# Graph-attention kernel: earlier start of the on-chip column gathers, with the section length, window prefetch distance and SBUF buffers resized to make room

A Trainium2 kernel in Tile, reviewed for correctness before it was run.

## The reference

~~~python
import numpy as np
import jax
import jax.numpy as jnp
def _softmax(x, axis=-1):
    return jax.nn.softmax(x, axis=axis)
def _gelu(x):
    return jax.nn.gelu(x, approximate=True)
def _silu(x):
    return jax.nn.silu(x)
def _sigmoid(x):
    return jax.nn.sigmoid(x)
def _layernorm(x, axis=-1, eps=1e-05):
    m = jnp.mean(x, axis=axis, keepdims=True)
    v = jnp.var(x, axis=axis, keepdims=True)
    return (x - m) / jnp.sqrt(v + eps)
def _scatter_add(tgt, idx, src, axis=0):
    return tgt.at[idx].add(src)
def _segment_sum(src, seg, n):
    return jax.ops.segment_sum(src, seg, n)
kernel_name = 'mk_gnn_resnorm_d1_gnn_r8_36cd62'
def setup_inputs(seed: int=0):
    np.random.seed(seed)
    _w = jnp.asarray
    def _rec_inputs():
        import jax
        import jax.numpy as jnp
        _gk = jax.random.key(seed)
        x = -0.000202 + 1 * jax.random.normal(jax.random.fold_in(_gk, 1), (12500, 128), jnp.float32)
        _s = jax.random.randint(jax.random.fold_in(_gk, 2), (100000,), 0, 12500, jnp.int32)
        _d = jax.random.randint(jax.random.fold_in(_gk, 3), (100000,), 0, 12500, jnp.int32)
        _loop = jnp.arange(12500, dtype=jnp.int32)
        src = jnp.concatenate([_s, _d, _loop])
        dst = jnp.concatenate([_d, _s, _loop])
        _o = jnp.argsort(dst, stable=True)
        src = src[_o]
        dst = dst[_o]
        edge_attr_128 = -4.21973e-05 + 0.999841 * jax.random.normal(jax.random.fold_in(_gk, 11), (212500, 128), jnp.float32)
        return (x, src, dst, edge_attr_128)
    x, src, dst, edge_attr_128 = _rec_inputs()
    def _L0_gnn_setup():
        import jax, jax.numpy as jnp
        import numpy as np
        NUM_HEADS = 8
        BN_EPS = 1e-05
        ATTN_EPS = 1e-06
        key = jax.random.key(seed)
        N, E, D = (6250, 75000, 128)
        ks = jax.random.split(key, 7)
        s = 1.0 / np.sqrt(D).astype(np.float32)
        return {'x': jax.random.normal(ks[0], (N, D), jnp.float32), 'edge_attr': jax.random.normal(ks[1], (E, D), jnp.float32), 'WQ': jax.random.normal(ks[2], (D, D), jnp.float32) * s, 'WK': jax.random.normal(ks[3], (D, D), jnp.float32) * s, 'WV': jax.random.normal(ks[4], (D, D), jnp.float32) * s, 'WE': jax.random.normal(ks[5], (D, D), jnp.float32) * s, 'bn_gamma': jnp.ones((D,), jnp.float32), 'bn_beta': jnp.zeros((D,), jnp.float32), 'edge_index': jax.random.randint(ks[6], (2, E), 0, N, dtype=jnp.int32)}
    _L0_gnn_all = _L0_gnn_setup()
    _L0_gnn_in = {k: v for k, v in _L0_gnn_all.items() if k in ('WQ', 'WK', 'WV', 'WE', 'bn_gamma', 'bn_beta')}
    del _L0_gnn_all
    return {'x': x, 'src': src, 'dst': dst, 'edge_attr_128': edge_attr_128, 'L0_gnn_WQ': _L0_gnn_in['WQ'], 'L0_gnn_WK': _L0_gnn_in['WK'], 'L0_gnn_WV': _L0_gnn_in['WV'], 'L0_gnn_WE': _L0_gnn_in['WE'], 'L0_gnn_bn_gamma': _L0_gnn_in['bn_gamma'], 'L0_gnn_bn_beta': _L0_gnn_in['bn_beta']}
def reference(x, src, dst, edge_attr_128, L0_gnn_WQ, L0_gnn_WK, L0_gnn_WV, L0_gnn_WE, L0_gnn_bn_gamma, L0_gnn_bn_beta):
    import jax
    import jax.numpy as jnp
    def _L0_gnn_ref(x, edge_attr, WQ, WK, WV, WE, bn_gamma, bn_beta, edge_index):
        import jax, jax.numpy as jnp
        import numpy as np
        NUM_HEADS = 8
        BN_EPS = 1e-05
        ATTN_EPS = 1e-06
        N, D = x.shape
        H = NUM_HEADS
        dh = D // H
        Q = (x @ WQ).reshape(N, H, dh)
        K = (x @ WK).reshape(N, H, dh)
        V = (x @ WV).reshape(N, H, dh)
        Eh = (edge_attr @ WE).reshape(-1, H, dh)
        src, dst = (edge_index[0], edge_index[1])
        score = K[src] * Q[dst] / jnp.sqrt(jnp.float32(dh)) * Eh
        score = jnp.exp(jnp.clip(score.sum(-1, keepdims=True), -5.0, 5.0))
        msg = V[src] * score
        wV = jax.ops.segment_sum(msg, dst, num_segments=N)
        Z = jax.ops.segment_sum(score, dst, num_segments=N)
        h_attn = (wV / (Z + ATTN_EPS)).reshape(N, D)
        h = x + h_attn
        mean = h.mean(axis=0)
        var = jnp.mean((h - mean) ** 2, axis=0)
        return (h - mean) * jax.lax.rsqrt(var + BN_EPS) * bn_gamma + bn_beta
    edge_index = jnp.stack([src, dst])
    x = _layernorm(x + _L0_gnn_ref(x, edge_attr_128, L0_gnn_WQ, L0_gnn_WK, L0_gnn_WV, L0_gnn_WE, L0_gnn_bn_gamma, L0_gnn_bn_beta, edge_index), axis=-1)
    return x
_drawn_inputs = setup_inputs
def setup_inputs(seed=0):
    import zlib
    import numpy as np
    out = dict(_drawn_inputs(seed))
    spreads = {'L0_gnn_bn_gamma': (1.0, 0.2), 'L0_gnn_bn_beta': (0.0, 0.1)}
    factors = {}
    for name, (base, spread) in spreads.items():
        noise = np.random.default_rng([zlib.crc32(name.encode()), seed]).standard_normal(out[name].shape)
        drawn = base * np.exp(spread * noise) if base else spread * noise
        out[name] = jnp.asarray(drawn.astype(out[name].dtype))
    for name, factor in factors.items():
        out[name] = (out[name] * factor).astype(out[name].dtype)
    return out
~~~

## The kernel before

This version passed the check below.

Parts that the change does not touch are left out, as marked.

~~~python
from contextlib import ExitStack
import concourse.bass as bass
import concourse.tile as tile
from concourse import mybir
from concourse.bass import ds
from concourse._compat import with_exitstack
F32 = mybir.dt.float32
BF16 = mybir.dt.bfloat16
U8 = mybir.dt.uint8
I32 = mybir.dt.int32
AF = mybir.ActivationFunctionType
OP = mybir.AluOpType
AX = mybir.AxisListType
ET = mybir.EngineType
P = 128
H = 8
DH = 16
W = P + H
G = 12
U = 6
B = 4
WN = 64
CH = 512
NSLOT = 5
NX = 6
EARLY = 3
RUN = 32
ROWS = P
LATE = 6
RQ = 4
SEC = RUN * U
RING = 1024
MARGIN = 64
PAD = 2 * MARGIN + WN
COLS = 108
LOAD = 12
V_LOAD = 12
ROOM = 16
R_PITCH = 32
PITCH = 144
FIRST_COL = 6
COL_LAG = 3
EXP_AT = 3
WINDOW_AT = 5
SP_ROWS = 24
FIRST_ROW = 6
ROW_LAG = 2
NSEM = 6
V_COLS = 54
V_PITCH = 80
HX = 19584
FULL_BANKS = [("ps_e", (0, 1, 2, 3), "eeee"), ("ps_e", (4, 5, 6, 7), "qqee"), ("ps_e", (8, 9, 10, 11), "eeqq"),
              ("ps_e", (4, 5, 10, 11), "eeee"), ("ps_q", (0, 1, 2, 3), "qqqq"), ("ps_q", (6, 7, 8, 9), "qqqq")]
RX = 78688
LAST = [3, 2]
def plan(N, T):
    n, r = divmod(T - sum(LAST), U)
    sizes = [U] * n + [r] * (r > 0) + list(LAST)
    assert n > 1 and len(sizes) % 2 == 0
    starts = [sum(sizes[:g]) for g in range(len(sizes))]
    cuts = list(range(0, N - 64, CH)) + [N - 64, N]
    due = {}
    at = [t * N // T for t in starts]
    low = [max(0, a - MARGIN) for a in at]
    high = [min(N, a + MARGIN) for a in at]
    for j, c in enumerate(cuts[1:]):
        need = (c + (64 if c < N - CH else 24)) * T
        g = next((g for g, t in enumerate(starts) if t * N >= need), None)
        if g is not None:
            due.setdefault(g, []).append(j)
            low[g] = max(low[g], c)
    shift = [a // RING * RING - PAD + RING * wraps(a, b) for a, b in zip(low, high)]
    return sizes, starts, cuts, due, [float(a) for a in low + high + shift]
def wraps(low, high):
    return high + WN > (low // RING + 1) * RING
def col_plan(sizes):
    full = sizes.count(U) // 2
    groups, end = [], P
    while FIRST_COL + -(-end // COLS) - 1 + COL_LAG < full:
        groups.append(max(NX, FIRST_COL + -(-end // COLS) - 1 + COL_LAG))
        end += P
    assert sorted(set(groups)) == groups
# ... lines 83 to 95 left out
def v_plan(sizes):
    full, used = sizes.count(U) // 2, set(row_plan(sizes))
    tiles, at, end = [], [], P
    while True:
        m = FIRST_COL + -(-end // V_COLS)
        g = m + COL_LAG - 1
        while g in used:
# ... lines 103 to 131 left out
):
    nc = tc.nc
    N, D = out.shape
    T = src.shape[1]
    NW = dstb.shape[1]
    usizes, ustarts, cuts, due, bounds = plan(N, T)
    NG = NW // 2
    sizes = [usizes[2 * g] + usizes[2 * g + 1] for g in range(NG)]
    starts = [ustarts[2 * g] for g in range(NG)]
    NCH = len(cuts) - 1
    assert D == P and NW == len(usizes)
    PSUM = {"ps_e": 4, "ps_q": 2}
    ctx.enter_context(tc.manual_schedule())
    consts = ctx.enter_context(tc.tile_pool(name="consts", bufs=1))
    dram = ctx.enter_context(tc.tile_pool(name="dram", bufs=1, space=bass.MemoryType.DRAM))
    rows = ctx.enter_context(tc.tile_pool(name="rows", bufs=1))
    lps = ExitStack()
    pps = ExitStack()
    psp = pps.enter_context(tc.tile_pool(name="psum", bufs=1, space=bass.MemoryType.PSUM))
    wp = lps.enter_context(tc.tile_pool(name="work", bufs=2))
    tps = ExitStack()
    tab = tps.enter_context(tc.tile_pool(name="table", bufs=1))
    late = []
    kvd = dram.tile([N, 2 * P], F32, name="kvd")
    full = usizes.count(U) // 2
    hT = dram.tile([P, N], F32, name="hT")
    assert usizes[:2 * full] == [U] * (2 * full)
    relT = dram.tile([2, full * U, P], U8, name="relT")
    rel_end = dram.tile([T - full * G, P], U8, name="rel_end")
    small_ps = psp.tile([P, 4 * P], F32, name="ps_m", bufs=1)
    sum_ps = psp.tile([P, 4 * P], F32, name="ps_a", bufs=1)
# ... lines 163 to 167 left out
    SRC, REL = {}, {}
    def section(names, s, of):
        n = min(SEC, T - s * SEC)
        t = wp.tile([P, SEC], I32, name=names, bufs=2)
# ... lines 172 to 177 left out
    def part(secs, e, n):
        a = e % SEC
        assert a + n <= SEC
        return secs[e // SEC][:, a:a + n]
    load_section(0)
    nc.scalar.dma_start(SRC[0][:, :nxg * G], src[:, :nxg * G])
    w_kv = consts.tile([P, 2 * P], F32, name="w_kv")
    nc.sync.dma_start(w_kv[:, :P], wk)
    nc.sync.dma_start(w_kv[:, P:], wv)
    col_ids = consts.tile([P, 2 * PITCH], I32, name="col_ids")
    v_ids = consts.tile([P, 2 * V_PITCH], I32, name="v_ids")
    row_ids = consts.tile([P, 2 * R_PITCH], I32, name="row_ids")
    hx = consts.tile([P, N + P], F32, name="hx")
    hx8 = hx.bitcast(U8)
    loaded = [0]
    def load_xT(upto):
        while loaded[0] < min(upto, N):
            c = loaded[0]
            n = min(512 if c < 1024 else 1024, N - c)
            nc.sync.dma_start(hx[:, c:c + n], xT[:, c:c + n])
            loaded[0] += n
    load_xT(1024)
    base_i = consts.tile([P, NW], I32, name="base_i")
    base_at = consts.tile([1, NW], I32, name="base_at")
    w_q = consts.tile([P, P], F32, name="w_q")
    w_e = consts.tile([P, P], F32, name="w_e")
    gb = consts.tile([P, 2], F32, name="gb")
    def load_rest():
        nc.scalar.dma_start(base_i, bass.AP(tensor=dstb.tensor, offset=dstb.offset, ap=[[0, P], [1, NW]]))
        nc.scalar.dma_start(REL[0], dst[:, :SEC])
        nc.scalar.dma_start(w_q, wq)
        nc.scalar.dma_start(w_e, we)
        nc.scalar.dma_start(SRC[0][:, nxg * G:], src[:, nxg * G:SEC])
    def load_last():
        for j in (0, 1):
            fill_ring(j)
        load_col_ids()
        load_section(1)
        nc.sync.dma_start(gb[:, 0:1], gamma)
        nc.sync.dma_start(gb[:, 1:2], beta)
    def xt_tile():
        if late:
            return late[0].tile([P, 4, P], F32, name="xtl", bufs=1)
        return tab.tile([P, 4, P], F32, name="xt", bufs=2)
    io_i = xt_tile().bitcast(I32)[:, 0, :]
    nc.gpsimd.iota(io_i, pattern=[[1, P]], base=0, channel_multiplier=0)
    pi_i = consts.tile([P, 1], I32, name="pi_i")
    nc.gpsimd.iota(pi_i, pattern=[[0, 1]], base=0, channel_multiplier=1)
    nc.vector.tensor_copy(iota_ps, io_i)
    piota = consts.tile([P, 1], F32, name="piota")
    nc.vector.tensor_copy(piota, pi_i)
    ident = consts.tile([P, P], F32, name="ident")
    nc.vector.tensor_scalar(ident, iota_ps, piota, None, op0=OP.is_equal)
    wiota = consts.tile([P, 1], F32, name="wiota")
    nc.vector.tensor_copy(wiota[:WN], piota[:WN])
    nc.vector.tensor_scalar(wiota[WN:], piota[WN:], float(-WN), None, op0=OP.add)
    cent = consts.tile([P, P], F32, name="cent")
    nc.vector.tensor_scalar(cent, ident, -1.0 / P, None, op0=OP.add)
    ones = consts.tile([P, 1], F32, name="ones")
    nc.vector.memset(ones, 1.0)
    eps = consts.tile([P, 1], F32, name="eps")
    nc.vector.memset(eps, 1e-5)
    nc.vector.memset(hx[:, N:], 0.0)
    stats = consts.tile([P, NCH, 6], F32, name="stats")
    KV, XG, SLOT, PAIR = {}, {}, {}, {}
# ... lines 243 to 246 left out
    def slot(i):
        return rows.tile([P, 2 * G * P], F32, name=f"slot{i}")
    first = slot(NSLOT).rearrange("p (h c d) -> p h c d", c=B, d=2 * P)
    def table_tile(q):
        return first[:, q % 6] if q % 6 < 3 else tab.tile([P, B, 2 * P], F32, name="t", bufs=3)
# ... lines 252 to 262 left out
    BY = {}
# ... lines 264 to 270 left out
    def pace(step):
        if queued:
            f, *a = queued.pop(0)
            tc.add_manual_dep(f(*a).ins, step.ins.name,
# ... lines 275 to 286 left out
    XV = {}
    nc.vector.memset(row_ids, 0)
    rows_in = [tc.alloc_semaphore(f"rows_in{i}") for i in range(NSEM)]
    kvb = kvd.bitcast(U8).rearrange("n d -> (n d)")
    BY_ROW = {}
    XC = {}
    nc.vector.memset(col_ids, 0)
    def load_ids(to, n, first, total, batch=ROOM):
        two = to.rearrange("p (k n) -> p k n", k=2)
        m, rest = divmod(total, 2 * n)
        for p, j, k, c, w in ((0, 0, m, 2, n), (m, 0, 1, 1, min(rest, n)), (m, 1, 1, 1, rest - n)):
            for b, a in enumerate(range(0, w, batch)):
                u = min(batch, w - a)
                if k:
# ... lines 301 to 310 left out
            nc.vector.tensor_scalar(ids, ids, 4, HX, op0=OP.mult, op1=OP.add)
    def whole_words(at, start, last):
        return at.with_bounds(min_val=start, max_val=start + 4 * last, guaranteed_mod_val=0, out_of_modulus=4)
    def load_at(engine, ids, q, pitch, k, n, of):
        at, n = q % 2 * pitch + k * ROOM, min(of, n - k * of)
        _, offs = nc.values_load_multi_w_load_instructions(
            ids[q // 2:q // 2 + 1, at:at + n], engines=(engine,), min_val=HX,
            max_val=HX + 4 * (N - 1), skip_runtime_bounds_check_because="node ids")
        return [o.with_bounds(min_val=HX, max_val=HX + 4 * (N - 1), guaranteed_mod_val=0, out_of_modulus=4)
                for o in offs]
    def column(at):
        return hx8[:, ds(at - HX, 4)].bitcast(F32)
    OFFV = {}
    def load_v(g, k):
        q = g - FIRST_COL
        if 0 <= q < -(-tot_v // V_COLS):
            OFFV[g, k] = load_at(ET.DVE, v_ids, q, V_PITCH, k, V_COLS, V_LOAD)
    def fetch_v(g, k, a=0, n=V_LOAD):
        offs = OFFV.get((g, k), ())[a:a + n]
        for r, off in zip(range((g - FIRST_COL) * V_COLS + k * V_LOAD + a, tot_v), offs):
            t = r // P
            if t not in XV:
                XV[t] = late[0].tile([P, P], F32, name="xv", bufs=2)
            nc.vector.tensor_copy(XV[t][:, r % P:r % P + 1], column(off))
    OFFS = {}
    def load_cols(g, k):
        q = g - FIRST_COL
        if 0 <= q < -(-tot // COLS):
            OFFS[g, k] = load_at(ET.Activation, col_ids, q, PITCH, k, COLS, LOAD)
    def fetch_cols(g, k):
        for r, off in zip(range((g - FIRST_COL) * COLS + k * LOAD, tot), OFFS.get((g, k), ())):
            t = col_tiles[r // P]
            if t not in XC:
                XC[t] = late[0].tile([P, P], F32, name="xc", bufs=3)
            nc.scalar.activation(XC[t][:, r % P:r % P + 1], column(off), AF.Copy)
    def col_tile(g):
        q = (g - FIRST_COL) * COLS
        return col_tiles[q // P - 1] if 0 < q // P <= len(col_tiles) and q % P < COLS else None
    def fetch_rows(g):
        q = g - FIRST_ROW
        if not 0 <= q < -(-tot_rows // SP_ROWS):
            return
        for b, c in enumerate(range(0, SP_ROWS, LOAD)):
            at, n = q % 2 * R_PITCH + b * ROOM, min(LOAD, SP_ROWS - c)
            _, offs = nc.values_load_multi_w_load_instructions(
                row_ids[q // 2:q // 2 + 1, at:at + n], engines=(ET.SP,), min_val=0,
                max_val=(N - 1) * 8 * P, skip_runtime_bounds_check_because="node ids")
            fetch_some(range(q * SP_ROWS + c, tot_rows), offs)
    def fetch_some(rs, offs):
        for r, off in zip(rs, offs):
            k = r // P
            if r % P == 0:
                BY_ROW[k] = late[0].tile([P, 2 * P], F32, name="byrow", bufs=2)
            d = nc.sync.dma_start(BY_ROW[k][r % P:r % P + 1, :].bitcast(U8), kvb[ds(off, 8 * P)].unsqueeze(0))
            d.then_inc(rows_in[k % NSEM], 16)
            tc.no_tile_sem_insts.add(d.ins.name)
# ... lines 367 to 374 left out
    PAIRS = {}
    def cols_mm(g, v=False):
        t = XV[v_at.index(g)] if v and g in v_at else XC[col_tile(g)] if not v and col_tile(g) is not None else None
        if t is not None:
            PAIRS[g, v] = psp.tile([P, 4, P], F32, name="ps_e", bufs=PSUM["ps_e"]).rearrange("p a b -> p (a b)")[:, :2 * P]
# ... lines 380 to 411 left out
    def wide():
        t = psp.tile([P, 4, P], F32, name="ps_q", bufs=2) if turn[0] % 2 else turned()
        return t.rearrange("p (a b) d -> p a (b d)", b=2)
    def turned():
        return psp.tile([P, 4, P], F32, name="ps_e", bufs=PSUM["ps_e"])
    XT = {}
# ... lines 418 to 423 left out
    def project(g, a, ps_kv, act=None):
        for c in (0, 2):
            ps = ps_kv()
            for j in (0, 1):
                nc.tensor.matmul(ps[:, j, :], XT[g, a][:, c + j, :], w_kv, start=True, stop=True)
            evac(KV[g](a + c, a + c + 2, 0, 2 * P), ps, act)
        if a == G - B and (g % 2 or g == nxg - 1):
            free.append(PAIR[g // 2])
            load_kv()
    def within(f, g):
        return f(g) if 0 <= g < NG else None
    runs = []
    for w, k in enumerate(usizes):
        if runs and runs[-1][2] == k and runs[-1][1] - runs[-1][0] < RUN:
            runs[-1][1] = w + 1
        else:
            runs.append([w, w + 1, k])
    def rel(e, n):
        return part(REL, e, n).bitcast(F32)
    def vw(r, as_int=False):
        a = part(REL, ustarts[r[0]], (r[1] - r[0]) * r[2])
        return (a if as_int else a.bitcast(F32)).rearrange("p (g k) -> p g k", k=r[2])
    def bc(a, r):
        return a[:, r[0]:r[1], None].to_broadcast([P, r[1] - r[0], r[2]])
    base_f = consts.tile([P, NW], F32, name="base_f")
    lim = consts.tile([P, NW], F32, name="lim")
    keep = consts.tile([P, NG], F32, name="keep")
    carry = consts.tile([P, NG], F32, name="carry")
    bad = consts.tile([P, len(runs) + 1], F32, name="bad")
    low, high, shift = (bounds[k * NW:(k + 1) * NW] for k in range(3))
    ring = consts.tile([P, 2 * PAD + RING], F32, name="ring")
    ring_i = consts.tile([1, NW], I32, name="ring_i")
    ring8 = ring.bitcast(U8)
    def in_ring(c, n):
        return ring[:, PAD + c % RING:PAD + c % RING + n]
    def fill_ring(j):
        c, n = j * CH, min(CH, N - j * CH)
        nc.sync.dma_start(in_ring(c, n), xT[:, c:c + n])
    def keep_h(j):
        if j < NY - 2:
            nc.sync.dma_start(hT[:, j * CH:(j + 1) * CH], in_ring(j * CH, CH))
            fill_ring(j + 2)
    def locate_ring():
        def line(k):
            t = xt_tile().rearrange("p a b -> p (a b)")[0:1, :NW]
            if k < 3:
                nc.sync.dma_start(t, thr[:, k * NW:(k + 1) * NW])
            return t
        assert NW <= 4 * P
        at, by = line(0), line(1)
        nc.vector.tensor_tensor(at, at, base_f[0:1, :], op=OP.max)
        nc.vector.tensor_tensor(at, at, by, op=OP.min)
        by = line(2)
        nc.vector.tensor_tensor(ring_i, at, by, op=OP.subtract)
        nc.vector.tensor_scalar(ring_i, ring_i, 4, RX, op0=OP.mult, op1=OP.add)
        nc.vector.tensor_tensor(at, at, base_f[0:1, :], op=OP.not_equal)
        nc.vector.memset(bad[:, len(runs):], 0.0)
        nc.vector.tensor_reduce(bad[0:1, len(runs):], at, axis=AX.X, op=OP.add)
    def locate():
        nc.vector.tensor_copy(base_f, base_i)
        nc.vector.tensor_scalar(base_at, base_i[0:1, :], 4, HX, op0=OP.mult, op1=OP.add)
        nc.vector.tensor_sub(lim[:, :NW - 1], base_f[:, 1:], base_f[:, :NW - 1])
        nc.vector.memset(lim[:, NW - 1:], float(P))
        of = lim.rearrange("p (g h) -> p g h", h=2)
        for h in (0, 1):
            r = slice(h * WN, (h + 1) * WN)
            nc.vector.tensor_scalar(keep[r], of[r, :, h], wiota[r], None, op0=OP.is_gt)
        nc.vector.memset(carry[:WN], 0.0)
        nc.vector.tensor_scalar(carry[WN:], of[WN:, :, 1], wiota[WN:], None, op0=OP.is_equal)
        nc.vector.tensor_scalar(lim, lim, WN - 0.5, None, op0=OP.min)
    def place(r, later=None):
        nc.vector.tensor_copy(vw(r), vw(r, True))
        nc.vector.tensor_tensor(vw(r), vw(r), bc(base_f, r), op=OP.subtract)
        n = (r[1] - r[0]) // 2
        if n:
            t = wp.tile([P, RUN // 2], F32, name="ends", bufs=2)
            a = [v.rearrange("p (g h) k -> p g h k", h=2)[:, :, 0, r[2] - 1]
                 for v in (vw(r)[:, :2 * n, :], bc(lim, [r[0], r[0] + 2 * n, r[2]]))]
            ENDS.extend(t[:, i:i + 1] for i in range(n))
            nc.vector.tensor_tensor(t[:, :n], *a, op=OP.is_equal)
# ... lines 504 to 521 left out
    def store_places(t, n):
        row = wp.tile([P, P], U8, name="relrow", bufs=2)
# ... lines 524 to 530 left out
    ENDS = []
# ... lines 532 to 536 left out
    RB = {}
    def places(h, g, n):
        return bass.AP(tensor=relT.tensor, offset=relT.offset + (h * full + g) * U * P, ap=[[0, WN], [1, n * U * P]])
    def load_quad(q):
        t = late[0].tile([P, RQ, U * P], U8, name="rbq", bufs=2)
# ... lines 542 to 546 left out
    def load_rel(g):
        if g // RQ in quads:
            return
        RB[g] = wp.tile([P, U * P], U8, name="rb", bufs=2)
# ... lines 551 to 554 left out
    mv = consts.tile([P, 2], F32, name="mv")
    ab = consts.tile([P, 2], F32, name="ab")
    flat = stats.rearrange("p c k -> p (c k)")
    NPRE = NCH - 3
    pre = consts.tile([P, 3], F32, name="pre")
    nc.vector.memset(pre[:, 0:1], 1.0)
    npre = consts.tile([P, 3], F32, name="npre")
# ... lines 562 to 574 left out
    warm = consts.tile([P, 1], F32, name="warm")
    bad_i = consts.tile([1, 1], I32, name="bad_i")
    def check(i):
        if i < len(runs):
            tmp = xt_tile().rearrange("p a b -> p (a b)")[:, :RUN * U] \
                .rearrange("p (g k) -> p g k", k=U)
            r = runs[i]
            v = tmp[:, :r[1] - r[0], :r[2]]
            nc.vector.tensor_tensor(v, vw(r), bc(lim, r), op=OP.is_gt)
            n, k = (r[1] - r[0]) // 2 * 2 or 1, max(1, r[2] - 1)
            if r[0] % 2 == 0 and r[2] > 1:
                first = [a[:, :n].rearrange("p (a b) k -> p a b k", b=min(n, 2))[:, :, 0, :k]
                         for a in (v, vw(r), bc(lim, r))]
                nc.vector.tensor_tensor(*first, op=OP.is_ge)
            else:
# ... lines 590 to 592 left out
        elif i == len(runs):
            t = wp.tile([P, 1], F32, name="bad1", bufs=1)
# ... lines 595 to 601 left out
    NY = -(-N // B4)
    assert B4 == CH
    XR = {}
# ... lines 605 to 619 left out
    EA, OH, OT, XW, BASE, MSG, OS, AT, AGG = ({} for _ in range(9))
# ... lines 621 to 627 left out
        return [(name, range(a, b), kind * (b - a)) for name, kind in (("ps_e", "e"), ("ps_q", "q"))
                for a, b in halves(g)]
    def load(i):
        EA[i] = wp.tile([P, G, P], F32, name="ea", bufs=2)
        nc.sync.dma_start(EA[i].rearrange("p a b -> p (a b)")[:, :nt(i) * P],
                          eaT[:, starts[i] * P:(starts[i] + nt(i)) * P])
    def project_main(g):
        part = [table_tile(3 * (g % 2) + a) for a in range(G // B)]
        KV[g] = lambda a, b, c, n=P: part[a // B][:, a % B:a % B + b - a, c:c + n]
        for a in range(0, G, B):
            project(g, a, lambda: turned().rearrange("p (a b) d -> p a (b d)", b=2), True)
    def load_base(g):
        if g not in BASE and g < NG:
            n = 2 if g % 2 == 0 and g + 1 < NG else 1
            _, at = nc.values_load_multi_w_load_instructions(
                base_at[0:1, 2 * g:2 * (g + n)], engines=(ET.Activation,), min_val=HX, max_val=HX + 4 * N,
                skip_runtime_bounds_check_because="node ids")
            at = [whole_words(a, HX, N) for a in at]
            for k in range(n):
                BASE[g + k] = at[2 * k:2 * k + 2]
    def q_window(g):
        load_base(g)
        XW[g] = wp.tile([P, P], F32, name="xw", bufs=8)
        for h in (0, 1):
            nc.scalar.activation(XW[g][:, h * WN:(h + 1) * WN], hx8[:, ds(BASE[g][h] - HX, 4 * WN)].bitcast(F32), AF.Copy)
    def onehot(g):
        n, m = usizes[2 * g], usizes[2 * g + 1]
        k = n + m
        t = wp.tile([P, G * WN + 1], F32, name="oh", bufs=3)
        one = t[:, :k * WN].rearrange("p (a b) -> p a b", b=WN)
        OH[g] = [one[:, j, :] for j in range(k)] + [ENDS[g] if g < len(ENDS) else t[:, G * WN:]]
        r = rel(starts[g], k)
        if g >= len(ENDS):
            assert g == NG - 1
            nc.vector.tensor_tensor(OH[g][k], r[:, n - 1:n], lim[:, 2 * g:2 * g + 1], op=OP.is_equal)
        by(("one", g), nc.vector.tensor_tensor(one, iota_ps[:, None, :WN].to_broadcast([P, k, WN]),
                                               r[:, :, None].to_broadcast([P, k, WN]), op=OP.is_equal))
    def turned_onehot(g):
        OT[g] = wp.tile([P, U * P], F32, name="ot", bufs=2)
        if usizes[2 * g] == usizes[2 * g + 1] == U:
            by(("ot", g), nc.vector.tensor_scalar(OT[g], RB[g], wiota, None, op0=OP.is_equal))
        else:
            for h in (0, 1):
                r, m = slice(h * WN, (h + 1) * WN), usizes[2 * g + h] * P
                nc.vector.tensor_scalar(OT[g][r, :m], RB[g][r, :m], wiota[r], None, op0=OP.is_equal)
    PQ, QS = {}, {}
    def q_mm(g):
        PQ[g] = sum_ps[:, W:W + P]
        return nc.tensor.matmul(PQ[g], XW[g], w_q, start=True, stop=True)
    def q_out(g):
        QS[g] = wp.tile([P, P], F32, name="qs", bufs=2)
        nc.scalar.activation(QS[g], PQ[g], AF.Copy, scale=0.25)
    BANK, FACTOR = {}, {}
    def eh_mm(g):
        BANK[g] = []
        for name, tiles, kinds in banks(g):
            BANK[g].append(psp.tile([P, B, P], F32, name=name, bufs=PSUM[name]))
            for k, (j, kind) in enumerate(zip(tiles, kinds)):
                FACTOR[kind, g, j] = BANK[g][-1][:, k, :]
                if kind == "e":
# ... lines 688 to 695 left out
    SENT, PARTS = {}, {}
    SS, RZ = {}, {}
# ... lines 698 to 701 left out
    def in_runs(g, tiles):
        runs = [[tiles[0], tiles[0] + 1]]
        for j in tiles[1:]:
            if j == runs[-1][1] and (g in SLOT or j % B):
                runs[-1][1] += 1
            else:
                runs.append([j, j + 1])
        return runs
    def products(g, which=None):
        for i, (_, tiles, _) in enumerate(banks(g)):
            if which is not None and i not in which:
                continue
            by_k, runs = BANK[g][i][:, :len(tiles), :], in_runs(g, tiles)
            if g in SLOT and len(runs) == 2:
                (a, b), (c, d) = runs
                n = b - a
                assert c - a == G // 2 and d - c == n
                kv = KV[g](0, G, 0).rearrange("p (h t) d -> p h t d", h=2)[:, :, a:b, :]
                step = nc.vector.tensor_tensor(kv, kv, by_k.rearrange("p (h t) d -> p h t d", h=2), op=OP.mult)
            else:
                k = 0
                for a, b in runs:
                    kv = KV[g](a, b, 0)
                    step = nc.vector.tensor_tensor(kv, kv, by_k[:, k:k + b - a, :], op=OP.mult)
                    k += b - a
            PARTS.setdefault(g, []).append(step)
    def scores(g, h=None):
        if not h:
            SS[g] = wp.tile([P, G, H], F32, name="s", bufs=1)
# ... lines 731 to 734 left out
    def clip_exp(g, h=None):
        a, b = (0, nt(g)) if h is None else halves(g)[h]
        if not h:
            MSG[g] = wp.tile([P, G, W], F32, name="msg", bufs=2)
        s = SS[g][:, a:b, :]
        nc.vector.tensor_scalar(s, s, 5.0, -5.0, op0=OP.min, op1=OP.max)
        by(("exp", g), nc.scalar.activation(exp_ps(g)[:, a:b, :], s, AF.Exp))
        nc.scalar.activation(MSG[g][:, a:b, P:], s, AF.Exp)
# ... lines 743 to 754 left out
    def gather_sum(g):
        AGG[g] = sum_ps[:, :W]
        n, m = usizes[2 * g:2 * g + 2]
        assert min(n, m) > 1
        for j in range(max(n, m)):
            if j == min(n, m) - 1:
                if g:
# ... lines 762 to 767 left out
    def sums_out(g):
        OS[g] = wp.tile([P, W], F32, name="os", bufs=2)
        nc.scalar.activation(OS[g], AGG[g], AF.Copy)
    def denom(g):
        RZ[g] = wp.tile([P, H], F32, name="rz", bufs=2)
# ... lines 773 to 775 left out
    def attn(g):
        AT[g] = wp.tile([P, P], F32, name="at", bufs=2)
# ... lines 778 to 780 left out
    NEW = {}
    def add_x(g):
        NEW[g] = ps = (psp.tile([P, 4, P], F32, name="ps_q", bufs=2)[:, 0, :] if NG - 3 <= g < NG - 1 else
                       small_ps[:, P:2 * P] if g >= NG - 4 else sum_ps[:, W + P:W + 2 * P])
        nc.tensor.matmul(ps, AT[g], ident, start=True, stop=False)
        return nc.tensor.matmul(ps, ident, XW[g], start=False, stop=True)
    AT_RING = {}
    def load_ring(g):
# ... lines 789 to 809 left out
    NB = -(-N // P)
# ... lines 811 to 814 left out
    def table_rows(b):
# ... lines 816 to 830 left out
        if full == 4:
            nc.sync.dma_start(kvd[b * P:(b + 4) * P, :].rearrange("(p c) d -> p c d", c=4), t)
        elif full > 0:
            nc.sync.dma_start(kvd[b * P:(b + full) * P, :].rearrange("(c p) d -> p c d", p=P), t[:, :full, :])
        if b + 4 > N // P and N % P:
            r0 = N // P * P
            nc.sync.dma_start(kvd[r0:N, :], t[:N - r0, N // P - b, :])
        while len(queued) > max(0, nxg * G - 11 - 12 * (b // 4 + 1) // 5):
            pace(step)
    NQ = -(-NB // 4)
    early = min(EARLY, nxg)
    piece = {}
    for k in range(G // B * early):
        piece.setdefault(3 + k * (NQ - 4) // (G // B * early), []).append((k // (G // B), B * (k % (G // B))))
    steps = [[(locate,)], [(place, runs[0])], [(locate_ring,)], [(q_mm, 0), (q_out, 0)],
             [(load_rel, 0)], [(load, 0)], [(load_rel, 1)], [], [], [], [(turned_onehot, 0)],
             [(turned_onehot, 1)]]
    first_step = NQ - len(steps) - 5
    assert first_step > 3 and max(piece) < first_step + 14
    windows = {first_step + 2: (0, 1), first_step + 8: (2, 3)}
    for q in range(NQ):
        for w in windows.get(q, ()):
            q_window(w)
        load_xT((q + 5) * 4 * P)
        if q == 2:
# ... lines 856 to 859 left out
                kv_view(g, (i, slot(i)))
            turn_x(g, a)
        table_rows(4 * q)
        for g, a in piece.get(q, []):
            project(g, a, wide)
        k = q - first_step
        if 0 <= k < len(steps):
            for f, *a in steps[k]:
                f(*a)
    while queued:
        f, *a = queued.pop(0)
        f(*a)
    table[0] = True
    load_kv()
    load(1)
    load_rel(2)
    eh_mm(0)
    qe_mm(0)
    for k in (1, 2):
        q_mm(k)
        q_out(k)
    onehot(0)
    placed = {i: max(4, r[0] // 2 - 12) for i, r in enumerate(runs)}
    checks = {NG // 8: [0], NG - 6: [len(runs)]}
    for i in range(1, len(runs)):
        checks.setdefault(placed[i] + 2, []).append(i)
    assert max(placed.values()) + 2 < NG - 6
    steady[0] = True
    def bn_parts(a, b):
        for w in range(a, b):
            for j in due.get(w, []):
                bn_part(j)
                keep_h(j)
    AHEAD = [0, 1, 2, 3, 4, 5, 6, 12, 18]
    BANKS = ["ps_e", "ps_e", "ps_e", "ps_e", "ps_q", "ps_q", "ps_a", "ps_m"]
    def blocks(i):
        n = width(i)
        return [(k, min(P, n - k * P)) for k in range(-(-n // P))]
    def part_of_x(i, ps):
        for k, m in blocks(i):
            nc.tensor.matmul(ps[:m, k, :], old(i)[:, k * P:k * P + m], cent, start=(k == 0), stop=False)
    PX = {}
    def ahead(i):
        if i in AHEAD:
            r = BANKS[i % len(BANKS)]
            PX[i] = psp.tile([P, 4, P], F32, name=r, bufs=BANKS.count(r))
# ... lines 906 to 913 left out
    for g in range(NG - 2):
        within(load_rel, g + 3)
        if (g + 6) % RQ == 0 and (g + 6) // RQ in quads:
            load_quad((g + 6) // RQ)
        fetch_rows(g)
        within(load, g + 2)
        within(products, g)
        cols_mm(g, True)
        cols_mm(g)
        load_v(g, 1)
        bn_parts(2 * g - 9, 2 * g - 7)
        fetch_v(g, 0, 0, 2)
        within(scores, g)
        load_v(g, 2)
        fetch_v(g, 0, 2, 2)
        for k in range(EXP_AT):
# ... lines 930 to 932 left out
            if k == 0:
                cols_out(g, True)
                cols_out(g)
        within(clip_exp, g)
        load_cols(g, EXP_AT)
        within(turned_onehot, g + 2)
        if g >= 2:
            denom(g - 2)
# ... lines 941 to 947 left out
        if late_x:
            for a in range(0, G, B):
                turn_x(g + 1, a, True)
            project_main(g + 1)
        within(eh_mm, g + 1)
        within(qe_mm, g + 1)
        paced = g >= LATE + 4
        if not paced:
            issue()
        else:
            issue(G)
        within(onehot, g + 1)
        if paced:
            for step in (SENT[g - 1], *PARTS[g], BY["at", g - 2], BY["one", g + 1], *((BY["ot", g + 2],) if ("ot", g + 2) in BY else ()),
                         BY["exp", g]):
                pace(step)
        load_v(g, 3)
        fetch_v(g, 2)
        within(message, g)
        load_v(g, 4)
        load_v(g + 1, 0)
        for k in range(EXP_AT, -(-COLS // LOAD)):
            fetch_cols(g, k)
            if k == WINDOW_AT:
                within(q_window, g + 4)
            if (k + 1) * LOAD < COLS:
                load_cols(g, k + 1)
            else:
                load_cols(g + 1, 0)
        rows_out(g)
        fetch_v(g, 3)
        fetch_v(g, 4)
        within(add_x, g - 3)
        within(q_mm, g + 3)
        within(gather_sum, g - 1)
        if g >= 3:
            x_out(g - 3, (0,))
        within(q_out, g + 3)
        if g >= 3:
            x_out(g - 3, (1,))
        if g % 2:
            load_base(g + 5)
        elif g >= 2:
            load_ring(g - 2)
        within(sums_out, g - 1)
        if g == 2:
            load_last()
            addresses()
        if g % (RUN // 2) == 2 and g > 2 and (g // (RUN // 2) + 1) * SEC < T:
            load_section(g // (RUN // 2) + 1)
        for i, r in enumerate(runs):
            if i and g == placed[i]:
                place(r, placing)
        place_step(turn_places)
        within_checks(g)
        while free and todo and todo[0] in done and not pending:
            load_x()
        if g == NG - 3:
            assert done >= set(range(NPRE))
            norm_first()
        if g == LATE - 1:
            tps.close()
            late.append(tps.enter_context(tc.tile_pool(name="late", bufs=1)))
        if g == LATE - 2:
            free.append(NSLOT)
# ... lines 1013 to 1085 left out
    def last_stage(fin, bank, PX):
        Y, PY, V = {}, {}, {}
        pick = fin.tile([P, P], BF16, name="pick", bufs=1)
# ... lines 1089 to 1091 left out
        shift = fin.tile([P, P], BF16, name="shift", bufs=1)
        scaled_cent = fin.tile([P, P], F32, name="scaled_cent", bufs=1)
        def residual(i):
# ... lines 1095 to 1097 left out
            Y[i] = fin.tile([P, B4], F32, name="y", bufs=8)
# ... lines 1099 to 1103 left out
            else:
                t = fin.tile([P, B4], F32, name="ah", bufs=2)[:, :n]
# ... lines 1106 to 1108 left out
        def split_shift():
            ps = bank(7)[:65, 0, :]
            nc.tensor.matmul(ps, ab[:, 1:2].to_broadcast([P, 65]), cent, start=True, stop=True)
            rest = fin.tile([P, P], F32, name="rest", bufs=1)
            mid = fin.tile([P, P], BF16, name="mid", bufs=1)
# ... lines 1114 to 1119 left out
        def centred(i):
# ... lines 1121 to 1130 left out
            if i < 2:
                nc.tensor.matmul(ps, ab[:, 1:2].to_broadcast([P, P]), cent[:, None, :].to_broadcast([P, 4, P]),
                                 start=False, stop=True)
            elif full or i in on_vector:
                nc.tensor.matmul(ps, pick[:65], shift[:65, None, :].to_broadcast([65, 4, P]), start=not full,
                                 stop=full)
# ... lines 1137 to 1144 left out
        def variance(p):
            v = fin.tile([P, 2, 4, 1], F32, name="v", bufs=4)
# ... lines 1147 to 1149 left out
            for h, i in sorted(enumerate(p), key=lambda e: e[1] not in by_reduce):
                if i in by_reduce:
                    sq4 = fin.tile([P, 4, P], F32, name="sq4", bufs=2)
                    nc.scalar.activation(sq4, PY[i], AF.Square, scale=P ** -0.5)
                    nc.vector.tensor_reduce(v[:, h, :, 0], sq4, axis=AX.X, op=OP.add)
                else:
                    sq = fin.tile([P, P], F32, name="sq")
# ... lines 1157 to 1160 left out
        def scaled(p):
            v = V[p[0]]
            nc.vector.reciprocal(spread(p), spread(p))
            o = fin.tile([P, 2, 4, P], F32, name="o")
            for h, i in enumerate(p):
                bl = blocks(i)
                c, fb = i * B4, sum(m == P for _, m in bl)
# ... lines 1168 to 1191 left out
    with tc.tile_pool(name="fin", bufs=3) as fin:
        last_stage(fin, lambda i: psp.tile([P, 4, P], F32, name=BANKS[i % 8], bufs=BANKS.count(BANKS[i % 8])), PX)
    pps.close()
    with tc.If(flag[0] != 0):
# ... lines 1196 to 1200 left out
        with tc.tile_pool(name="fin", bufs=3) as fin, \
                tc.tile_pool(name="fps", bufs=8, space=bass.MemoryType.PSUM) as fps:
            last_stage(fin, lambda i: fps.tile([P, 4, P], F32, name="ps_y", bufs=8), {})
def any_order(tc, N, T, hx, xT, src, dst, eaT, w_q, w_e, kvd, dram, ident, stats, cuts):
    nc = tc.nc
    NB = -(-N // P)
    qd = dram.tile([NB * P + P, P], F32, name="qd")
    acc = dram.tile([NB * P + P, W], F32, name="acc")
    with tc.tile_pool(name="ao", bufs=1) as ap, \
            tc.tile_pool(name="ao_ps", bufs=1, space=bass.MemoryType.PSUM) as pp:
        nc.sync.dma_start(hx[:, :N], xT)
        zero = ap.tile([P, W], F32, name="zero")
        nc.vector.memset(zero, 0.0)
        for b in range(NB + 1):
            nc.sync.dma_start(acc[b * P:(b + 1) * P, :], zero)
            qs = ap.tile([P, P], F32, name="qs", bufs=2)
            if b < NB:
                n = min(P, N + P - b * P)
                ps = pp.tile([P, P], F32, name="ps_q", bufs=2)
# ... lines 1220 to 1224 left out
        si = ap.tile([P, 1], I32, name="si")
        di = ap.tile([P, 1], I32, name="di")
        df = ap.tile([P, 1], F32, name="df")
        ea = ap.tile([P, P], F32, name="ea1")
        kv = ap.tile([P, 2 * P], F32, name="kv1")
        qe = ap.tile([P, P], F32, name="qe1")
        ac = ap.tile([P, W], F32, name="ac1")
        sel = ap.tile([P, P], F32, name="sel")
        s = ap.tile([P, H], F32, name="s1")
        msg = ap.tile([P, W], F32, name="msg1")
        with tc.For_i(0, T) as t:
# ... lines 1236 to 1245 left out
            dt = pp.tile([P, P], F32, name="ps_d")
            nc.tensor.transpose(dt, df.to_broadcast([P, P]), ident)
            nc.vector.tensor_scalar(sel, dt, df, None, op0=OP.is_equal)
            eh = pp.tile([P, P], F32, name="ps_e1")
# ... lines 1250 to 1252 left out
            nc.vector.tensor_reduce(s, qe.rearrange("p (h d) -> p h d", d=DH), axis=AX.X, op=OP.add)
            nc.vector.tensor_scalar(s, s, 5.0, -5.0, op0=OP.min, op1=OP.max)
            nc.scalar.activation(msg[:, P:], s, AF.Exp)
            nc.vector.tensor_tensor(
                msg[:, :P].rearrange("p (h d) -> p h d", d=DH), kv[:, P:].rearrange("p (h d) -> p h d", d=DH),
                msg[:, P:, None].to_broadcast([P, H, DH]), op=OP.mult)
            sm = pp.tile([P, W], F32, name="ps_s")
# ... lines 1260 to 1263 left out
        for b in range(NB):
            n = min(P, N - b * P)
            a = ap.tile([P, W], F32, name="a", bufs=2)
            nc.sync.dma_start(a, acc[b * P:(b + 1) * P, :])
            r = ap.tile([P, H], F32, name="r", bufs=2)
            nc.vector.tensor_scalar(r, a[:, P:], 1e-6, None, op0=OP.add)
            nc.vector.reciprocal(r, r)
            at = ap.tile([P, P], F32, name="at1", bufs=2)
# ... lines 1272 to 1274 left out
            ps = pp.tile([P, P], F32, name="ps_q", bufs=2)
# ... lines 1276 to 1279 left out
def lay_out(x, src, dst, edge_attr_128, L0_gnn_WQ, L0_gnn_WK, L0_gnn_WV, L0_gnn_WE, L0_gnn_bn_gamma,
# ... lines 1281 to 1283 left out
    N, E = x.shape[0], src.shape[0]
    T = -(-E // P)
# ... lines 1286 to 1308 left out
def kernel(**inputs):
# ... lines 1310 to 1312 left out
    N = np.asarray(inputs["x"]).shape[0]
    arrays = lay_out(**inputs)
    nc = bacc.Bacc("TRN2", target_bir_lowering=False, num_devices=1)
    args = [nc.dram_tensor(k, a.shape, mybir.dt.from_np(a.dtype), kind="ExternalInput").ap()
            for k, a in arrays.items()]
    args.append(nc.dram_tensor("out", (N, P), F32, kind="ExternalOutput").ap())
# ... lines 1319 to 1323 left out
~~~

## The change

The change starts the ScalarE and VectorE column gathers at group 3 instead of group 6, so that fewer early edge tiles go through the other gather path. The gather tiles `xc` and `xv` move into the `work` pool, because the `late` pool does not exist that early. The space comes from shorter index sections (`RUN = 28`), one `xw` buffer less with the window prefetched three groups ahead, two `xc` buffers instead of three, and `base_i` sharing the bytes of `lim`. The placement of each section moves to `r[0] // 2 - 11` to follow the new section length.

~~~diff
--- before.py
+++ after.py
@@ -23,9 +23,9 @@
 CH = 512
 NSLOT = 5
 NX = 6
 EARLY = 3
-RUN = 32
+RUN = 28
 ROWS = P
 LATE = 6
 RQ = 4
 SEC = RUN * U
@@ -37,9 +37,9 @@
 V_LOAD = 12
 ROOM = 16
 R_PITCH = 32
 PITCH = 144
-FIRST_COL = 6
+FIRST_COL = 3
 COL_LAG = 3
 EXP_AT = 3
 WINDOW_AT = 5
 SP_ROWS = 24
@@ -196,9 +196,10 @@
             n = min(512 if c < 1024 else 1024, N - c)
             nc.sync.dma_start(hx[:, c:c + n], xT[:, c:c + n])
             loaded[0] += n
     load_xT(1024)
-    base_i = consts.tile([P, NW], I32, name="base_i")
+    lim = consts.tile([P, NW], F32, name="lim")
+    base_i = lim.bitcast(I32)
     base_at = consts.tile([1, NW], I32, name="base_at")
     w_q = consts.tile([P, P], F32, name="w_q")
     w_e = consts.tile([P, P], F32, name="w_e")
     gb = consts.tile([P, 2], F32, name="gb")
@@ -329,9 +330,9 @@
         offs = OFFV.get((g, k), ())[a:a + n]
         for r, off in zip(range((g - FIRST_COL) * V_COLS + k * V_LOAD + a, tot_v), offs):
             t = r // P
             if t not in XV:
-                XV[t] = late[0].tile([P, P], F32, name="xv", bufs=2)
+                XV[t] = wp.tile([P, P], F32, name="xv", bufs=2)
             nc.vector.tensor_copy(XV[t][:, r % P:r % P + 1], column(off))
     OFFS = {}
     def load_cols(g, k):
         q = g - FIRST_COL
@@ -340,9 +341,9 @@
     def fetch_cols(g, k):
         for r, off in zip(range((g - FIRST_COL) * COLS + k * LOAD, tot), OFFS.get((g, k), ())):
             t = col_tiles[r // P]
             if t not in XC:
-                XC[t] = late[0].tile([P, P], F32, name="xc", bufs=3)
+                XC[t] = wp.tile([P, P], F32, name="xc", bufs=2)
             nc.scalar.activation(XC[t][:, r % P:r % P + 1], column(off), AF.Copy)
     def col_tile(g):
         q = (g - FIRST_COL) * COLS
         return col_tiles[q // P - 1] if 0 < q // P <= len(col_tiles) and q % P < COLS else None
@@ -445,9 +446,8 @@
         return (a if as_int else a.bitcast(F32)).rearrange("p (g k) -> p g k", k=r[2])
     def bc(a, r):
         return a[:, r[0]:r[1], None].to_broadcast([P, r[1] - r[0], r[2]])
     base_f = consts.tile([P, NW], F32, name="base_f")
-    lim = consts.tile([P, NW], F32, name="lim")
     keep = consts.tile([P, NG], F32, name="keep")
     carry = consts.tile([P, NG], F32, name="carry")
     bad = consts.tile([P, len(runs) + 1], F32, name="bad")
     low, high, shift = (bounds[k * NW:(k + 1) * NW] for k in range(3))
@@ -646,9 +646,9 @@
             for k in range(n):
                 BASE[g + k] = at[2 * k:2 * k + 2]
     def q_window(g):
         load_base(g)
-        XW[g] = wp.tile([P, P], F32, name="xw", bufs=8)
+        XW[g] = wp.tile([P, P], F32, name="xw", bufs=7)
         for h in (0, 1):
             nc.scalar.activation(XW[g][:, h * WN:(h + 1) * WN], hx8[:, ds(BASE[g][h] - HX, 4 * WN)].bitcast(F32), AF.Copy)
     def onehot(g):
         n, m = usizes[2 * g], usizes[2 * g + 1]
@@ -878,9 +878,9 @@
     for k in (1, 2):
         q_mm(k)
         q_out(k)
     onehot(0)
-    placed = {i: max(4, r[0] // 2 - 12) for i, r in enumerate(runs)}
+    placed = {i: max(4, r[0] // 2 - 11) for i, r in enumerate(runs)}
     checks = {NG // 8: [0], NG - 6: [len(runs)]}
     for i in range(1, len(runs)):
         checks.setdefault(placed[i] + 2, []).append(i)
     assert max(placed.values()) + 2 < NG - 6
@@ -968,9 +968,9 @@
         load_v(g + 1, 0)
         for k in range(EXP_AT, -(-COLS // LOAD)):
             fetch_cols(g, k)
             if k == WINDOW_AT:
-                within(q_window, g + 4)
+                within(q_window, g + 3)
             if (k + 1) * LOAD < COLS:
                 load_cols(g, k + 1)
             else:
                 load_cols(g + 1, 0)
@@ -984,11 +984,11 @@
             x_out(g - 3, (0,))
         within(q_out, g + 3)
         if g >= 3:
             x_out(g - 3, (1,))
-        if g % 2:
-            load_base(g + 5)
-        elif g >= 2:
+        if g % 2 == 0:
+            load_base(g + 4)
+        if g % 2 == 0 and g >= 2:
             load_ring(g - 2)
         within(sums_out, g - 1)
         if g == 2:
             load_last()
~~~

## The check

The check is the build for the chip, then a run in the instruction-level simulator with its race detector on. The run must end, and the outputs must be finite and agree with the reference within bounds. The ways it can end:

A. it passes
B. a data race: two accesses to the same memory (SBUF, PSUM or DRAM) that nothing orders, a PSUM bank conflict among them
C. a semaphore race: a wait that different increments can meet, or an increment or clear that is not ordered with a wait and can change what the wait sees
D. deadlock or hang: instructions wait on each other for ever, whether the build finds the cycle, the simulator stops, or the run times out
E. NaN or inf turns up in an output or on the way
F. wrong values: finite, but they differ from the reference by more than the check allows
G. a read of memory that was never written or still holds another tile's data, or an access out of bounds
H. the build refuses the kernel: no space, an operand or instruction that the hardware rules do not allow, or a check of the builder such as low-precision accumulation
I. the chip stops the program with an error

## The review, before the run

Numbers used: N = 12500 and T = 1661, so there are 276 windows of six plus 3 and 2. That gives NW = 278, NG = 139, SEC = 168, and a section covers 14 groups.

**1. Section buffers against the check of run 0 (least trusted).** Sections are `wp.tile([P, SEC], I32, name=names, bufs=2)`, so section 2 needs the slot of section 0.
- The load condition `g % (RUN // 2) == 2 and g > 2` now first holds at g = 16, which calls `load_section(2)`. With RUN = 32 it held at g = 18.
- `checks = {NG // 8: [0], ...}` still puts `check(0)` at 139 // 8 = 17. `check(0)` reads `vw(runs[0])`, which is `REL[0]`. Before, 17 came ahead of 18; now it comes after 16.
- Section 2's DMA must therefore wait for a reader that the code issues one group later.
- `placed[2]` is 56 // 2 - 11 = 17, and `place(r, placing)` stands before `within_checks(g)` in the body. `place(runs[2])` on VectorE needs `REL[2]`.
- The cycle is: `place(runs[2])` waits for the section DMA, the DMA waits for `REL[0]`'s slot, and the slot waits for `check(0)`, which stands behind `place(runs[2])` on the same engine.
- `tc.manual_schedule()` should keep that order, and the build would find this as a deadlock over slots. Only moving `check(0)` ahead of the placement would avoid it.
- Later runs are safe: `check(i)` falls near 14i - 9, and section i + 2 is loaded at 14i + 16.

**2. Ids read before they are loaded.** With `FIRST_COL = 3`, the calls `load_cols(g + 1, 0)` and `load_v(g + 1, 0)` are already active at g = 2. They stand before `if g == 2: load_last()` and `addresses()`.
- `OFFS[3, 0]` therefore comes from the `nc.vector.memset(col_ids, 0)` state: zeros instead of 4·id + HX. The `v_ids` registers are equally early.
- `column(off)` becomes `ds(0 - HX, 4)`, 19584 bytes below `hx` and outside the tensor. The runtime bounds check is skipped.
- If the build succeeded, the first 12 columns of each gather would be bad: an out-of-bounds or unwritten read, NaN, or wrong values.

**3. `xw` with 7 buffers.** In steady state `q_window(g + 3)` precedes `add_x(g - 3)`, so exactly seven windows are live, which fits.
- At the start, `windows` has already filled group 3, and g = 0 fills `XW[3]` again. The abandoned tile has no reader and its slot returns to the free pool.
- If slots rotated strictly instead, `XW[6]` at g = 3 would wait for `add_x(0)`, issued later. This is a smaller deadlock risk.

**4. SBUF space.** Added: 1024 for `xv` and 1024 for `xc`. Saved: 1120 for `base_i`, 384 for the sections and 512 for `xw`. The net is +32 bytes per partition.
- The Trainium skill's SBUF page gives about 208 KiB usable. Summing the visible tiles comes within about 100 bytes of that, so it probably fits but cannot be proved from the visible code.

**5. `lim` and `base_i` share bytes.** `locate` reads `base_i` into `base_f` and `base_at` before `tensor_sub(lim...)` writes it. No later use is visible. Safe.

**6. `RX`.** Removing 1120 bytes moves `ring` from 78688 to 77568, while RX stays. If `load_ring` subtracts RX the way `column` subtracts HX, this costs only an extra address add.

**7. `load_base`.** At even g it loads groups g + 4 and g + 5. `q_window(g + 3)` always finds its pair already loaded, because groups 0 to 3 are loaded before the loop. Safe.

**8. `xc` with 2 buffers.** A group fills 108 columns, fewer than 128. Tile k is read by `cols_mm` before tile k + 2 is first written. Safe.

**9. `relT` slack.** For odd i the quad that holds group 14i loads at 14i - 8, and placement starts at 14i - 11 (for i = 1 at 4, because of the `max(4, ...)`). That is three groups (two for i = 1) where there were six, and likely enough.

**10. Numerics, PSUM banks and manual semaphores.** The arithmetic, the bank assignments and the `rows_in` counting are unchanged.

Item 1 fails at build time, ahead of anything item 2 would do in the run.

Chances: A 3%, B 3%, C 1%, D 58%, E 8%, F 5%, G 14%, H 7%, I 1%.
Forecast: D.

## The result

The version deadlocked.

~~~text
DeadlockException: Deadlock detected!
Tile rel_11083 (needed by I-11084, InstDMACopy from kernel.py::173) is waiting for a slot of tag 'rel' (without tag= or offset=, a tile's tag is its name) of pool 'work' (bufs=2); all of that tag's slots are held by rel_1347, rel_81.
If the tiles on a line above must be live at the same time, raise bufs= for their tag or give some of them another tag.
  line 1319, in kernel: with tile.TileContext(nc) as tc:
~~~

## The repair

A later version passed the same check. Against the failing version:

~~~diff
--- before.py
+++ after.py
@@ -45,19 +45,19 @@
 SP_ROWS = 24
 FIRST_ROW = 6
 ROW_LAG = 2
 NSEM = 6
 V_COLS = 54
 V_PITCH = 80
 HX = 19584
 FULL_BANKS = [("ps_e", (0, 1, 2, 3), "eeee"), ("ps_e", (4, 5, 6, 7), "qqee"), ("ps_e", (8, 9, 10, 11), "eeqq"),
               ("ps_e", (4, 5, 10, 11), "eeee"), ("ps_q", (0, 1, 2, 3), "qqqq"), ("ps_q", (6, 7, 8, 9), "qqqq")]
-RX = 78688
+RX = 77568
 LAST = [3, 2]
 def plan(N, T):
     n, r = divmod(T - sum(LAST), U)
     sizes = [U] * n + [r] * (r > 0) + list(LAST)
     assert n > 1 and len(sizes) % 2 == 0
     starts = [sum(sizes[:g]) for g in range(len(sizes))]
     cuts = list(range(0, N - 64, CH)) + [N - 64, N]
     due = {}
     at = [t * N // T for t in starts]
@@ -841,19 +841,19 @@
     early = min(EARLY, nxg)
     piece = {}
     for k in range(G // B * early):
         piece.setdefault(3 + k * (NQ - 4) // (G // B * early), []).append((k // (G // B), B * (k % (G // B))))
     steps = [[(locate,)], [(place, runs[0])], [(locate_ring,)], [(q_mm, 0), (q_out, 0)],
              [(load_rel, 0)], [(load, 0)], [(load_rel, 1)], [], [], [], [(turned_onehot, 0)],
              [(turned_onehot, 1)]]
     first_step = NQ - len(steps) - 5
     assert first_step > 3 and max(piece) < first_step + 14
-    windows = {first_step + 2: (0, 1), first_step + 8: (2, 3)}
+    windows = {first_step + 2: (0, 1), first_step + 8: (2,)}
     for q in range(NQ):
         for w in windows.get(q, ()):
             q_window(w)
         load_xT((q + 5) * 4 * P)
         if q == 2:
             load_rest()
         for g, a in piece.get(q, []):
             if a == 0:
                 i = free.pop(0)
@@ -874,19 +874,19 @@
     load(1)
     load_rel(2)
     eh_mm(0)
     qe_mm(0)
     for k in (1, 2):
         q_mm(k)
         q_out(k)
     onehot(0)
     placed = {i: max(4, r[0] // 2 - 11) for i, r in enumerate(runs)}
-    checks = {NG // 8: [0], NG - 6: [len(runs)]}
+    checks = {NG // 14: [0], NG - 6: [len(runs)]}
     for i in range(1, len(runs)):
         checks.setdefault(placed[i] + 2, []).append(i)
     assert max(placed.values()) + 2 < NG - 6
     steady[0] = True
     def bn_parts(a, b):
         for w in range(a, b):
             for j in due.get(w, []):
                 bn_part(j)
                 keep_h(j)
@@ -984,20 +984,21 @@
             x_out(g - 3, (0,))
         within(q_out, g + 3)
         if g >= 3:
             x_out(g - 3, (1,))
         if g % 2 == 0:
             load_base(g + 4)
         if g % 2 == 0 and g >= 2:
             load_ring(g - 2)
         within(sums_out, g - 1)
-        if g == 2:
+        if g == FIRST_COL - 3:
             load_last()
+        if g == FIRST_COL - 2:
             addresses()
         if g % (RUN // 2) == 2 and g > 2 and (g // (RUN // 2) + 1) * SEC < T:
             load_section(g // (RUN // 2) + 1)
         for i, r in enumerate(runs):
             if i and g == placed[i]:
                 place(r, placing)
         place_step(turn_places)
         within_checks(g)
         while free and todo and todo[0] in done and not pending:
~~~

## Which parts matter

Each of these was run through the same check:

- only the part of the repair at lines 54 to 54 (from `RX = 78688`) of the failing version: deadlocked, as before
- only the part of the repair at lines 850 to 850 (from `windows = {first_step + 2: (0, 1), first_step + 8: (2, 3)}`) of the failing version: deadlocked, as before
- only the part of the repair at lines 993 to 995 (from `if g == 2:`) of the failing version: deadlocked, as before
- the repair without its part at lines 54 to 54 (from `RX = 78688`) of the failing version: passed the check
- the repair without its part at lines 850 to 850 (from `windows = {first_step + 2: (0, 1), first_step + 8: (2, 3)}`) of the failing version: passed the check
- the repair without its part at lines 883 to 883 (from `checks = {NG // 8: [0], NG - 6: [len(runs)]}`) of the failing version: deadlocked, as before

## Why

**The fault.** `RUN = 28` makes each index section shorter and brings the reload of the section buffers forward. The place of `check(0)`, `checks = {NG // 8: [0], NG - 6: [len(runs)]}`, depends on neither `RUN` nor `SEC` and stayed where it was.

The sizes are NG = 139 and SEC = 28 · 6 = 168, so a section covers 14 groups. A section's `rel` tile has two slots. Section 0's tile is made before the table loop and filled by `load_rest()` inside it, section 1 is loaded by `load_last()`, and section 2 by the condition `g % (RUN // 2) == 2 and g > 2`, first true at g = 16. Section 2 is the third `rel` tile and needs section 0's slot.

In code order, the readers and writers around that slot are:

- g = 12: `onehot(13)`, the last one-hot build from section 0.
- g = 16: `load_section(2)`, the waiter. Its DMA needs the slot.
- g = 17: `place(r, placing)` for `runs[2]`, since `placed[2]` = 56 // 2 - 11 = 17. It reads and writes section 2 on VectorE.
- g = 17, later in the body: `within_checks(g)` with `check(0)`, since 139 // 8 = 17. It reads `vw(runs[0])`, which is section 0, so section 0's tile is the holder until then.

The DMA waits for `check(0)` to release the slot. `check(0)` stands behind `place(runs[2])` on VectorE, and that placement waits for the DMA. The message fits: one `rel` tile, needed by an `InstDMACopy`, "is waiting for a slot of tag 'rel'", and both slots are held by two earlier `rel` tiles. The message does not name the instructions that close the cycle; the placement is read from the code.

With `RUN = 32` the reload came at g = 18, one group after `check(0)` at 17, and the placement of `runs[2]` at 64 // 2 - 12 = 20. The old version passed with a margin of one group.

**The repair.** `checks = {NG // 14: [0], NG - 6: [len(runs)]}` puts `check(0)` at g = 9. The last use of section 0 is then `onehot(13)` at g = 12, well before g = 16. This is a cure: the same check runs on the same data after `place(runs[0])`, and nothing is switched off. The repair without this part deadlocked as before. That part moves only `check(0)`, so the deadlock depends on where `check(0)` stands; by reading, section 0's slot is the one the load waits for.

**The other parts.**

- `RX = 77568` has nothing to do with the fault: alone it deadlocked, and the repair without it passed.
- Dropping window 3 from `windows`, so that it is filled once, in the loop, is likewise unrelated, by the same two runs.
- Moving `load_last()` to g = 0 and `addresses()` to g = 1 does not cure the deadlock; alone it deadlocked. By reading, it addresses a second fault. With `FIRST_COL = 3`, `load_cols(g + 1, 0)` and `load_v(g + 1, 0)` at g = 2 read the id buffers before `if g == 2:` loads and converts them. The failing version stopped at the build, so this never showed.

**Not settled.** The `checks` part alone was not run, nor was the repair without the `load_last` part. The evidence therefore does not say how, or whether, the early id reads would have failed the check. Raising `bufs` for `rel`, as the message offers, was not run either.

## On a chip

The build stops, so no program reaches a chip. The cycle is one of real waits: if those waits were emitted as they stand, the load, the placement and the check would wait on each other for ever, and the Trainium skill's page "Debugging Trainium Hangs" lists an unsatisfiable set of dependencies as a cause of hangs. That the cycle closes through the placement rests on the code; nothing was run on a chip.

## The review in hindsight

The review forecast D and named the late `check(0)`, which the runs confirm as necessary to the deadlock. The deciding step was to put three trip numbers side by side: section 2's load at 16, `check(0)` at 139 // 8 = 17, and `place(runs[2])` also at 17 but earlier in the body. Comparing with the old load at 18 showed why the earlier version passed.

Read as a statement about repairs, one sentence claims too much: "Only moving `check(0)` ahead of the placement would avoid it." A third `rel` buffer, if SBUF has room for it, would also break the cycle as read; it was not run.

Item 3 left a smaller deadlock risk open for the second fill of `XW[3]`. The repair without the `windows` part passed, so that refill does no harm in the repaired kernel. Item 6 judged the stale `RX` harmless to the result, and the repair without the new `RX` passed.

Item 2, the ids read before they are loaded, matches a part of the repair, but no run shows what it would have done. The review rightly placed it after the build failure.

## What to carry to other kernels

When a constant that sets a buffer's reload period changes, list every reader of that buffer, late checks included, and compare each one's trip with the reload that takes its slot. A position derived from another quantity, as `NG // 8` is here, does not move with the period, and a margin of one trip is easily lost. Then look for the consumer of the new data: if it stands before the old data's last reader on the same engine, and that order is kept and no other slot is free, the slot wait closes into a cycle.
